# A change to a kernel

A Trainium2 kernel in raw Bass. Each change is traced through the code before it is run; then its result is given, and at the end why.

## The inputs

From the reference program:

~~~python
kernel_name = 'mk_decoder_preln_d4_seqx_r8_a0a6e4'
~~~

The reference program's inputs, by name, type and shape:

~~~text
x: float32 [16, 128, 128]
ctx_1024: float32 [16, 128, 128]
fside_SxS2_0: float32 [128, 128]
L0_attn_W_attn: float32 [128, 384]
L0_attn_W_proj: float32 [128, 128]
L0_xattn_ifgate_w: float32 [16, 384]
L0_xattn_ifgate_b: float32 [16]
L0_xattn_outnorm_w: float32 [128]
L0_ffn_w_gate: float32 [128, 8]
L0_ffn_w_noise: float32 [128, 8]
L0_ffn_Wd: float32 [8, 128, 64]
L0_ffn_bd: float32 [8, 64]
L0_ffn_Wu: float32 [8, 64, 128]
L0_ffn_bu: float32 [8, 128]
L1_attn_rotation_params: float32 [16, 8]
L1_attn_entangle_params: float32 [16, 8]
L1_xattn_ln_g: float32 [128]
L1_xattn_ln_b: float32 [128]
L1_xattn_cln_g: float32 [128]
L1_xattn_cln_b: float32 [128]
L1_xattn_Wq: float32 [128, 1024]
L1_xattn_Wkv: float32 [128, 128]
L1_xattn_Wo: float32 [1024, 128]
L1_xattn_Wff1: float32 [128, 1024]
L1_xattn_Wff2: float32 [512, 128]
L1_ffn_W1: float32 [512, 128]
L1_ffn_b1: float32 [512]
L1_ffn_W2: float32 [128, 512]
L1_ffn_b2: float32 [128]
L1_ffn_scale: float32 []
L2_attn_W_in: float32 [128, 512]
L2_attn_conv_w: float32 [256, 1, 4]
L2_attn_conv_b: float32 [256]
L2_attn_W_x: float32 [256, 96]
L2_attn_W_dt: float32 [64, 256]
L2_attn_b_dt: float32 [256]
L2_attn_A_log: float32 [256, 16]
L2_attn_D_param: float32 [256]
L2_attn_W_out: float32 [256, 128]
L2_xattn_W_q: float32 [128, 1024]
L2_xattn_W_k: float32 [128, 1024]
L2_xattn_W_v: float32 [128, 1024]
L2_xattn_W_out: float32 [1024, 128]
L2_xattn_b_out: float32 [128]
L2_ffn_w_gate: float32 [352, 128]
L2_ffn_w_up: float32 [352, 128]
L2_ffn_w_down: float32 [128, 352]
L3_attn_Wq: float32 [128, 512]
L3_attn_bq: float32 [512]
L3_attn_Wk: float32 [128, 512]
L3_attn_bk: float32 [512]
L3_attn_Wv: float32 [128, 512]
L3_attn_bv: float32 [512]
L3_attn_Wo: float32 [512, 128]
L3_attn_bo: float32 [128]
L3_attn_alpha: float32 [8, 64]
L3_attn_aug_param: float32 [1, 8, 64]
L3_attn_ln_scale: float32 [128]
L3_attn_ln_bias: float32 [128]
L3_xattn_w: float32 [1, 1, 128]
L3_xattn_u: float32 [1, 1, 128]
L3_ffn_gate_w: float32 [14, 128]
L3_ffn_w1: float32 [14, 128, 256]
L3_ffn_b1: float32 [14, 256]
L3_ffn_w2: float32 [14, 256, 128]
L3_ffn_b2: float32 [14, 128]
~~~

## The kernel

This version passes the check below. Parts that the changes do not touch are left out, as marked.

~~~python
from contextlib import ExitStack
import numpy as np
import concourse.bass as bass
from concourse import mybir
from concourse.alu_op_type import AluOpType as ALU
F32 = mybir.dt.float32
BF16 = mybir.dt.bfloat16
U32 = mybir.dt.uint32
I32 = mybir.dt.int32
ACT = mybir.ActivationFunctionType
AX = mybir.AxisListType
P = 128
NB = 16
D = 128
QUAD = 4
NQ = NB // QUAD
TOK = NB * P
QT = QUAD * P
# ... lines 19 to 71 left out
        self.nc, self.G, self.tag, self.stack, self.sems = nc, G, tag, ExitStack(), []
# ... lines 73 to 106 left out
def row_stats(nc, s, src, eps, twice=False):
    HALF = NB // 2
# ... lines 109 to 123 left out
        both, apart, spread, apart2 = (small[:, n, bs] for n in range(4))
# ... lines 125 to 151 left out
def variances(nc, dve, own, done, G, bs, eps, twice, link=None):
    st, both, apart, spread = (G.st[:, bs], *(G.spread[:, n, bs] for n in range(3)))
    link = link or Link(dve, own)
    link.note(nc.vector.tensor_tensor(apart, st[:, :, 0, 1], st[:, :, 1, 1], ALU.subtract))
    link.note(nc.vector.tensor_tensor(both, st[:, :, 0, 1], st[:, :, 1, 1], ALU.add))
    link(nc.vector.tensor_tensor(spread, st[:, :, 0, 2], st[:, :, 1, 2], ALU.add))
    link.note(nc.vector.tensor_scalar(G.mean[:, bs], both, 0.5, None, ALU.mult))
    link(nc.vector.tensor_tensor(apart, apart, apart, ALU.mult))
    link(nc.vector.scalar_tensor_tensor(apart, apart, D / 4, spread, ALU.mult, ALU.add))
    if twice:
        link(nc.vector.tensor_scalar(G.var[:, bs], apart, 1.0 / D, None, ALU.mult))
    nc.vector.tensor_scalar(G.rs[:, bs], apart, 1.0 / D, eps, ALU.mult, ALU.add).then_inc(done, 1)
def scales(nc, pool, own, done, G, bs, eps, twice):
    rs, rs2, var, neg_half = G.rs[:, bs], G.rs2[:, bs], G.var[:, bs], G.neg_half[:, bs]
    power = nc.gpsimd.tensor_tensor(rs, rs, neg_half, ALU.pow)
    if not twice:
        power.then_inc(done, 1)
# ... lines 169 to 175 left out
    nc.gpsimd.tensor_tensor(rs, rs, rs2, ALU.mult).then_inc(done, 1)
def normal(ops, G, b):
    return ops.tensor_scalar(G.xn[:, b, :], G.x[:, b, :], G.mean[:, b:b + 1], G.rs[:, b:b + 1], ALU.subtract, ALU.mult)
def keep_clock(nc, G, bank, n):
    for _ in range(n):
        nc.tensor.matmul(G.ps[:, bank, :], G.ident_bf[:], G.mask_kq_bf[:].unsqueeze(1).broadcast_to([P, 4, P]), start=True, stop=True)
class Ahead:
    def __init__(self, nc, G, s, first=NB - QUAD, twice=False, eps=1e-5):
        self.nc, self.G, self.first, self.twice, self.eps = nc, G, first, twice, eps
# ... lines 185 to 187 left out
        G.begun = self
    def stats(self, b):
        self.nc.vector.bn_stats(self.G.st[:, b, :, :].rearrange("p a c -> p (a c)"), self.G.x[:, b, :]).then_inc(self.seen, 1)
    def variances(self, dve):
        dve.wait_ge(self.seen, self.first)
        variances(self.nc, dve, self.own, self.ready, self.G, slice(0, self.first), self.eps, self.twice)
# ... lines 194 to 196 left out
    def apply(self, eng, ops, n):
        eng.wait_ge(self.scaled, 1)
        for b in range(self.applied, self.applied + n):
            normal(ops, self.G, b)
        self.applied += n
# ... lines 202 to 210 left out
class Rest:
    def __init__(self, nc, G, s, begun):
        self.nc, self.G, self.first, self.applied, self.twice, self.eps = nc, G, begun.first, begun.applied, begun.twice, begun.eps
# ... lines 214 to 216 left out
    def variances(self, dve):
        variances(self.nc, dve, self.own, self.ready, self.G, self.bs, self.eps, self.twice)
# ... lines 219 to 221 left out
    def share(self, b, me):
        return (b % QUAD == QUAD - 1) == bool(me)
# ... lines 224 to 236 left out
    def __init__(self, nc, G, s, weights, banks, gT=None, bT=None):
        self.nc, self.G, self.weights, self.banks, self.gT, self.bT = nc, G, weights, banks, gT, bT
        self.spent, G.spent = G.spent, []
        for handle in G.cleared:
            nc.release_semaphore(handle)
        G.cleared = []
        begun, G.begun = G.begun, None
# ... lines 244 to 251 left out
        nc, G = self.nc, self.G
# ... lines 253 to 259 left out
        nc, G = self.nc, self.G
        act.wait_ge(self.turned, q + 1)
        dst, bank = G.xnT[:, q * QUAD:(q + 1) * QUAD, :], heads4(G.ps[:, self.banks[q], :])
# ... lines 263 to 268 left out
def layernorm(nc, G, tag, weights, src=None, outT=None, eps=1e-5, gT=None, bT=None, also=None, also_act=None,
              also_pool=None, also_pe=None, fetch=None, more=(), twice=False):
# ... lines 271 to 273 left out
        src, begun, G.begun = (lambda b: G.x[:, b, :]), G.begun, None
    first, G.started = not G.started, True
    spent, G.spent = G.spent, []
    for handle in G.cleared:
        nc.release_semaphore(handle)
    G.cleared = []
# ... lines 280 to 364 left out
        self.ahead, self.beside, self.bias_ready = ahead, beside, bias_ready
def wide_attention(nc, G, cfg, gT=None, bT=None):
    U, DV, HALF = 2, 64, 4
    STEPS = NB * U
# ... lines 369 to 372 left out
    with Scope(nc, G, cfg.tag) as s:
# ... lines 374 to 390 left out
        ahead = Ahead(nc, G, s) if cfg.ahead else None
        names = [name for name, *_ in cfg.proj]
        engine = {name: eng for name, _, _, _, eng in cfg.proj}
# ... lines 394 to 429 left out
        def _(pe):
# ... lines 431 to 448 left out
            def scores(D):
                b, u = D // U, D % U
                pe.wait_ge(q_set, U * b + u + 1)
                pe.wait_ge(k_set, U * b + u + 1 if own else b + 1)
# ... lines 453 to 469 left out
            def times_v(D):
                b, u = D // U, D % U
                pe.wait_ge(copied, 2 * D + 2)
                pe.wait_ge(v_set, U * b + u + 1 if own else b + 1)
# ... lines 474 to 486 left out
            def finish(b):
                pe.wait_ge(o_copied, U * (b + 1))
# ... lines 489 to 547 left out
        def _(act):
# ... lines 549 to 553 left out
            def exponentials(D, n):
# ... lines 555 to 561 left out
                ins.then_inc(exped, 1)
# ... lines 563 to 591 left out
        def _(dve):
            def maximum(D, n):
# ... lines 594 to 597 left out
                if cfg.bias:
                    values = biased[:, D % 2, n, :]
                    nc.vector.tensor_tensor(values, S_of(D, n), cfg.bias(D % U, n), ALU.add).then_inc(bias_added, 1)
# ... lines 601 to 606 left out
            def invert(D, n):
                dve.wait_ge(exped, 2 * D + n + 1)
                after(dve, normed, 2 * (D - 2) + n + 1)
                nc.vector.reciprocal(recip[:, D % 2, n, :], row_sum[:, D % 2, n, :]).then_inc(inverted, 1)
            def add(b):
                dve.wait_ge(out_made, b + 1)
                if cfg.b_out is not None and b % QUAD == 0:
                    dve.wait_ge(x_ready, b // QUAD + 1)
                nc.vector.tensor_tensor(G.x[:, b, :], G.x[:, b, :], ring("out", b)[:, 0:P], ALU.add).then_inc(added, 1)
                if ahead:
                    dve.wait_ge(added, b + 1)
                    ahead.stats(b)
# ... lines 619 to 679 left out
def narrow_attention(nc, G, tag, w=None, q_scale=None, prepare=None):
    H, DH, U, VP = 16, 8, 2, 32
    SCALE = DH ** -0.5
    STEPS = NB * U
    projected = w is not None
# ... lines 685 to 688 left out
    first, G.started = not G.started, True
    with Scope(nc, G, tag) as s:
# ... lines 691 to 711 left out
        ahead = Ahead(nc, G, s, twice=not projected)
        DONE = OUT_LAG + U * ahead.first
        Q, K, V, E = (slice(n * P, (n + 1) * P) for n in range(4))
# ... lines 715 to 728 left out
        def _(pe):
# ... lines 730 to 752 left out
            def turn(t):
                if projected:
                    pe.wait_ge(evened, t + 1)
                else:
                    pe.wait_ge(exped, t + 1)
# ... lines 758 to 783 left out
            def finish(b):
# ... lines 785 to 790 left out
                else:
                    pe.wait_ge(o_copied, U * (b + 1))
# ... lines 793 to 802 left out
            if projected:
                project(0)
                pe.wait_ge(consts, 1)
                keep_clock(nc, G, O_BANK, 4)
            else:
                lead.tensor(pe, 1)
                keep_clock(nc, G, X_BANK, 10)
            for t in range(STEPS + OUT_LAG + 1):
                b, s_ = at(t)
                if t < STEPS:
                    scores(t)
                if not projected and t < OUT_LAG:
                    keep_clock(nc, G, X_BANK, 5)
# ... lines 816 to 821 left out
                if T_LAG <= t < STEPS + T_LAG:
# ... lines 823 to 825 left out
                if V_LAG <= t < STEPS + V_LAG:
# ... lines 827 to 830 left out
                if 0 <= v < STEPS and v % U == U - 1:
                    finish(v // U)
        @block.scalar
        def _(act):
            def take(b):
# ... lines 836 to 838 left out
                after(act, scored, U * (b - 1))
# ... lines 840 to 842 left out
                after(act, summed, U * (b - 3))
                heads = G.ps[:, X_BANK, V].rearrange("p (i j d) -> p j i d", i=4, j=4)
                nc.scalar.copy(v_heads[:, b % 4], heads).then_inc(p_taken, 1)
            def take_o(t):
                b, s_ = at(t)
                if projected:
                    if s_ == U - 1:
# ... lines 850 to 862 left out
            for t in range(STEPS + V_LAG + 1):
                b, s_ = at(t)
                if t < STEPS:
# ... lines 866 to 873 left out
                    ins.then_inc(exped, 1)
# ... lines 875 to 880 left out
                if V_LAG <= t < STEPS + V_LAG:
                    take_o(t - V_LAG)
        @block.vector
        def _(dve):
            def sums(t):
                dve.wait_ge(exped, t + 1)
# ... lines 887 to 900 left out
            def add(b):
                dve.wait_ge(out_made, b + 1)
                nc.vector.tensor_tensor(G.x[:, b, :], G.x[:, b, :], G.ps[:, X_BANK, E], ALU.add).then_inc(added, 1)
            def seen(b):
                dve.wait_ge(added, b + 1)
                ahead.stats(b)
                if b + 1 == ahead.first:
                    ahead.variances(dve)
# ... lines 909 to 917 left out
            if projected:
# ... lines 919 to 923 left out
                lead.rest.variances(dve)
            else:
# ... lines 926 to 928 left out
                lead.rest.variances(dve)
# ... lines 930 to 932 left out
            for t in range(STEPS + OUT_LAG + 1):
                b, s_ = at(t)
                if t < STEPS:
                    dve.wait_ge(scored, t + 1)
                    after(dve, exped, t - 1)
                    nc.vector.tensor_reduce(neg_max[:, t % 2, :], by_head(S_of(t), 8), AX.X, ALU.max, negate=True).then_inc(maxed, 1)
                if projected and 1 <= t < STEPS + 1:
                    sums(t - 1)
                if projected and t < 2:
                    lead.rest.late(dve, nc.vector, 0, t + 1 + t)
# ... lines 943 to 949 stand in the diff
                    dve.wait_ge(turned, v + 1)
                    after(dve, summed, v - 1)
                    if projected:
                        nc.vector.tensor_tensor(probsT[:, v % 2, :, :], by_head(T_all, 8),
                                                G.c["decay"].unsqueeze(1).broadcast_to([P, 8, P]), ALU.mult).then_inc(copied, 1)
                    else:
                        nc.vector.tensor_copy(probsT[:, v % 2, :, :], by_head(T_all, 8)).then_inc(copied, 1)
                v = t - OUT_LAG
# ... lines 958 to 963 stand in the diff
            def keys(b):
# ... lines 965 to 967 left out
                else:
                    lead.wait(pool, b)
                    source = G.xnT[:, b, :]
                after(pool, scored, U * (b - 1))
# ... lines 972 to 975 left out
                if not projected:
                    after(pool, summed, U * (b - 3))
# ... lines 978 to 985 left out
            for t in range(STEPS + OUT_LAG + 1):
                b, s_ = at(t)
                if projected and 0 < t <= STEPS:
# ... lines 989 to 998 left out
                if t > DONE and ahead.applied < ahead.first:
                    ahead.apply(pool, nc.gpsimd, 2)
# ... lines 1001 to 1011 left out
class Wkv:
    SCANS, PIECES = 4, 8
    def __init__(self, nc, G, s):
        self.nc, self.G, self.w = nc, G, G.w["l3_rwkv"]
# ... lines 1016 to 1030 left out
        nc, G = self.nc, self.G
# ... lines 1032 to 1037 left out
        quad = slice(t // 4 * QUAD, (t // 4 + 1) * QUAD)
# ... lines 1039 to 1042 left out
    def decay(self, pool):
        nc, keep = self.nc, self.keep
        for rows in (self.ek, self.ekv):
            nc.gpsimd.memset(rows[:, :, 0:1], 0.0)
            nc.gpsimd.memset(rows[:, :, 1 + P:2 + P], 0.0)
        link = Link(pool, self.zeroed)
        link(nc.gpsimd.memset(keep[:], 0.0))
        link(nc.gpsimd.memset(keep[:, :, 1:1 + P], 1.0))
        pool.wait_ge(self.ew_set, 1)
        flat = keep[:].rearrange("p b t -> p (b t)")
        nc.gpsimd.tensor_scalar(flat, flat, self.ew[:, 0:1], None, ALU.mult)
    def gpsimd(self, pool, t, wait_keys):
        nc, G = self.nc, self.G
        if t == 0:
            self.decay(pool)
# ... lines 1058 to 1099 left out
        quad = slice(q * QUAD, (q + 1) * QUAD)
# ... lines 1101 to 1103 left out
        quad = slice(q * QUAD, (q + 1) * QUAD)
# ... lines 1105 to 1125 left out
    LAST = NQ - 1
# ... lines 1127 to 1131 left out
        ahead = Ahead(nc, G, s)
# ... lines 1133 to 1163 left out
            def add(q):
                dve.wait_ge(out_made, q + 1)
                x = G.x[:, q * QUAD:(q + 1) * QUAD, :]
                nc.vector.tensor_tensor(x, x, heads4(G.ps[:, OUT[q % 2], :]), ALU.add).then_inc(added, 1)
                dve.wait_ge(added, q + 1)
# ... lines 1169 to 1205 left out
        self.nc, self.G, self.w = nc, G, G.w["l2_mamba"]
# ... lines 1207 to 1218 left out
        nc, G = self.nc, self.G
# ... lines 1220 to 1222 left out
        nc, G, TAPS = self.nc, self.G, self.TAPS
# ... lines 1224 to 1229 left out
        nc, G = self.nc, self.G
# ... lines 1231 to 1234 left out
        nc, G, w, NS = self.nc, self.G, self.w, self.NS
# ... lines 1236 to 1251 left out
        nc, G = self.nc, self.G
# ... lines 1253 to 1285 left out
        ahead = Ahead(nc, G, s)
# ... lines 1287 to 1405 left out
            def add(q):
                dve.wait_ge(out_made, q + 1)
                dve.wait_ge(biased, q + 1)
                x = G.x[:, q * QUAD:(q + 1) * QUAD, :]
                nc.vector.tensor_tensor(x, x, heads4(G.ps[:, OUT[q % 2], :]), ALU.add).then_inc(added, 1)
# ... lines 1411 to 1472 left out
def top_two(nc, dve, own, G, logits, top8, work, gates, n, nb=NB, link=None):
# ... lines 1474 to 1494 left out
def l0_mlstm_and_moe(nc, G):
    wm = G.w["l0_moe"]
    E, CH = 8, 4
    w = G.w["l0_mlstm"]
    H, DH, CAP, EPS = 8, 16, 15.0, 5e-5
# ... lines 1500 to 1502 left out
    with Scope(nc, G, "l0_mlstm") as s:
# ... lines 1504 to 1518 left out
        decay = s.sb("decay", [P, 2, H, P])
# ... lines 1520 to 1525 left out
        (prepared, gates_made, gates_set, logs_set, own, own_pool, rows_set, floor_set, cols_turned,
         cols_set, spread, high_set, high_taken, split_set, q_ready, e_made, s_made, exped, multiplied, summed, o_copied,
         o_turned, o_read, squared, ms_set, rrms_set, evened, added, half_set) = (s.sem(n) for n in (
             "prepared", "gates_made", "gates_set", "logs_set", "own", "own_pool", "rows_set",
             "floor_set", "cols_turned", "cols_set", "spread", "high_set", "high_taken", "split_set", "q_ready",
             "e_made", "s_made", "exped", "multiplied", "summed", "o_copied", "o_turned", "o_read", "squared", "ms_set", "rrms_set",
# ... lines 1532 to 1546 left out
        (n_ready, n_scaled, n_normed, n_turned, n_stored, rated, less_set, less_exped, picked_set, gates_turned, gates_stored,
         m_blank, split3, made, relued, m_multiplied, out_made, m_added, c_normed, c_turned, c_stored) = (s.sem(n) for n in (
             "n_ready", "n_scaled", "n_normed", "n_turned", "n_stored", "rated", "less_set", "less_exped", "picked_set", "gates_turned",
# ... lines 1550 to 1552 left out
        def prepare(dve):
# ... lines 1554 to 1557 left out
            wg = w["wg"].rearrange("p (a g h) -> p a g h", a=3, g=2)
            fourfold = lambda a: a.unsqueeze(2).broadcast_to([P, 2, 4, H])
            steps = lambda a: a.rearrange("p g (k c) -> p g k c", c=40)[:, :, :, 0:H]
            nc.vector.tensor_copy(steps(wq[:]), fourfold(wg[:, 0, :, :]))
            nc.vector.tensor_tensor(steps(wkv[:]), fourfold(wg[:, 1, :, :]), fourfold(wg[:, 2, :, :]), ALU.add)
# ... lines 1563 to 1577 left out
        layernorm(nc, G, "l0_mlstm", "l0_mlstm", more=("ctxT", "ctx1", "l0_moe", "l1_xattn"), also=prepare)
        ahead = Ahead(nc, G, s)
# ... lines 1580 to 1586 stand in the diff
        def _(pe):
            for gate in (1, 0):
                for k in range(4):
                    for weights_of, tokens in ((wq, G.xnT), (wkv, G.ctxT)):
                        for j in range(4):
                            mm = nc.tensor.matmul(G.ps[32 * j:32 * j + 32, G_BANK[gate], 0:P], weights_of[:, gate, 32 * k:32 * k + 32], tokens[:, 4 * j + k, :],
                                                  start=k == 0 and weights_of is wq, stop=k == 3 and weights_of is wkv, skip_group_check=True)
                mm.then_inc(gates_made, 1)
# ... lines 1595 to 1600 stand in the diff
                                          q_pair[rows, b, :, :], start=True, stop=True)
                if b == NB - 2:
# ... lines 1603 to 1612 stand in the diff
                    nc.tensor.matmul(G.ps[:, R_BANK, :], G.ident_bf[:], G.mask_kq_bf[:].unsqueeze(1).broadcast_to([P, 4, P]),
                                     start=True, stop=True)
            score(0)
            pe.wait_ge(gates_set, 1)
            keep_clock(6)
# ... lines 1618 to 1627 left out
            for part in range(2):
                for n in range(2):
                    keep_clock(2)
# ... lines 1631 to 1633 left out
            keep_clock(4)
            pe.wait_ge(floor_set, 1)
            nc.tensor.transpose(G.ps[:, 6, 0:P], floor_row[:], G.c["ident"]).then_inc(cols_turned, 1)
            def exponents(b):
                if b == 0:
                    pe.wait_ge(split_set, 2)
                after(pe, exped, b)
# ... lines 1641 to 1672 left out
            def turn_tokens(q):
                pe.wait_ge(n_normed, QUAD * (q + 1))
                pe.wait_ge(gates_stored, q)
                for j in range(QUAD):
                    mm = nc.tensor.transpose(G.ps[:, N_BANK, j * P:(j + 1) * P], G.xn[:, q * QUAD + j, :], G.c["ident"])
# ... lines 1678 to 1684 stand in the diff
            def turn_gates(q):
# ... lines 1686 to 1692 left out
            def make(q, c):
                pe.wait_ge(n_stored, q + 1)
                pe.wait_ge(gates_stored, q + 1)
                if (q, c) == (0, 0):
                    pe.wait_ge(exped, NB)
# ... lines 1698 to 1700 left out
                nc.tensor.matmul(G.ps[:, bank, :], wm["wd"][:, c * P:(c + 1) * P], G.xnT[:, quad(q), :], start=True, stop=True)
                nc.tensor.matmul(G.ps[:, bank + 1, :], spread3[:, c * P:(c + 1) * P], gatesT3[:, q % 2, :], start=True, stop=True)\
                  .then_inc(made, 1)
            def give(q):
                pe.wait_ge(m_multiplied, CH * (q + 1))
                after(pe, m_added, q)
                for j in range(QUAD):
                    tok = slice(j * P, (j + 1) * P)
                    for c in range(CH):
                        nc.tensor.matmul(G.ps[:, Y_BANK, tok], gated[:, q % 2, c, tok], wm["wu"][:, c * P:(c + 1) * P],
# ... lines 1711 to 1721 left out
            for b in range(NB):
                exponents(b)
# ... lines 1724 to 1729 stand in the diff
            turn_gates(0)
            for q in range(NQ):
# ... lines 1732 to 1740 left out
                if q + 1 < NQ:
                    rate(q + 1)
# ... lines 1743 to 1747 left out
        def _(act):
# ... lines 1749 to 1776 left out
            def take_tokens(q):
                act.wait_ge(n_turned, q)
                nc.scalar.copy(G.xnT[:, quad(q), :], heads4(G.ps[:, N_BANK, :])).then_inc(n_stored, 1)
            for b in range(NB):
                act.wait_ge(e_made, b + 1)
                after(act, multiplied, b - 1)
                nc.scalar.activation(decay[:, b % 2, :, :].rearrange("p (k h) t -> p k (h t)", k=2), G.ps[:, 0:2, :],
                                     ACT.Exp).then_inc(exped, 1)
# ... lines 1785 to 1788 left out
            def exponentials(q):
                act.wait_ge(less_set, q + 1)
# ... lines 1791 to 1796 left out
            def relu(q, c):
                act.wait_ge(made, CH * q + c + 1)
                after(act, m_multiplied, CH * q + c - 1)
                nc.scalar.activation(hidden[:, c % 2, :], G.ps[:, M_BANK[c % 2], :], ACT.Relu, bias=wm["bd"][:, c:c + 1])\
# ... lines 1801 to 1824 left out
        def _(dve):
# ... lines 1826 to 1867 left out
            def spreads(q):
                link.catch()
                variances(nc, dve, own, n_ready, G, quad(q), 1e-5, False, link)
            def normals(q):
                dve.wait_ge(n_scaled, q + 1)
# ... lines 1873 to 1882 stand in the diff
            def share(q):
                dve.wait_ge(less_exped, q + 1)
                link(nc.vector.tensor_tensor(gates[:], gates[:], weight[:], ALU.mult))
                link(nc.vector.tensor_reduce(total[:], gates[:], AX.X, ALU.add))
                link(nc.vector.reciprocal(total[:], total[:]))
                link(nc.vector.tensor_scalar(total[:], total[:], 0.5, None, ALU.mult))
                link(nc.vector.tensor_tensor(gates[:], gates[:], along(total[:], [P, QUAD, E]), ALU.mult))
                after(dve, gates_turned, q)
                for n in range(2):
                    link(nc.vector.tensor_copy(gates3[:, :, n, :], gates[:]))
                    link(nc.vector.tensor_tensor(gates[:], gates[:], gates3[:, :, n, :], ALU.subtract))
                nc.vector.tensor_copy(gates3[:, :, 2, :], gates[:]).then_inc(picked_set, 1)
# ... lines 1895 to 1899 left out
            def add(q):
                dve.wait_ge(out_made, q + 1)
                nc.vector.tensor_tensor(G.x[:, quad(q), :], G.x[:, quad(q), :], heads4(G.ps[:, Y_BANK, :]), ALU.add).then_inc(m_added, 1)
                dve.wait_ge(m_added, q + 1)
# ... lines 1904 to 1915 stand in the diff
                dve.wait_ge(s_made, b + 1)
                after(dve, summed, b - 1)
# ... lines 1918 to 1932 stand in the diff
            normals(1)
# ... lines 1934 to 1940 left out
            choose(1)
            close(PAIRS - 4)
            share(1)
            close(PAIRS - 3)
            spreads(2)
# ... lines 1946 to 1952 left out
            choose(2)
            close(PAIRS - 2)
            share(2)
            close(PAIRS - 1)
            spreads(3)
# ... lines 1958 to 1963 left out
            choose(3)
            for b in range(NB)[quad(0)]:
                ahead.stats(b)
            share(3)
# ... lines 1968 to 1970 left out
            for c in range(CH):
# ... lines 1972 to 1975 left out
                if c == 1:
                    ahead.variances(dve)
            ahead.apply(dve, nc.vector, 8)
# ... lines 1979 to 1982 left out
        def _(pool):
            nc.gpsimd.memset(minus_half[:], -0.5).then_inc(half_set, 1)
            for q in range(NQ):
# ... lines 1986 to 1990 left out
                nc.gpsimd.tensor_tensor(q_pair[:, quad(q), :, :], G.xnT[:, quad(q), :].unsqueeze(2).broadcast_to([P, QUAD, 2, P]),
# ... lines 1992 to 2018 left out
def l2_mamba(nc, G, kept):
# ... lines 2020 to 2024 left out
    LAST = NQ * NS - 1
# ... lines 2026 to 2031 left out
    with Scope(nc, G, "l2_mamba") as s:
# ... lines 2033 to 2054 left out
        XD_BANK, DT_BANK, OUT_BANK, BC_BANK = 6, 6, 6, 7
        lead = Lead(nc, G, s, "l2_mamba", (4, 5, 4, 5))
        ahead = Ahead(nc, G, s)
# ... lines 2058 to 2068 left out
        def _(pe):
            def convolve(q, half, tap):
# ... lines 2071 to 2075 left out
                mm = nc.tensor.matmul(bank4(X_BANK[half])[:, :, back:], w_conv[:, half, tap, :],
                                      G.xnT[:, q * QUAD:(q + 1) * QUAD, 0:P - back], start=back == 0, stop=tap == 0)
                if tap == 0:
                    mm.then_inc(conv_made, 1)
            def z_branch(q, half):
# ... lines 2081 to 2084 left out
                nc.tensor.matmul(G.ps[:, X_BANK[half], :], w["w_in"][:, (2 + half) * P:(3 + half) * P],
                                 G.xnT[:, q * QUAD:(q + 1) * QUAD, :], start=True, stop=True).then_inc(z_made, 1)
            def x_bc(q, half):
                pe.wait_ge(xc_set, 2 * q + 2 - half)
                mm = nc.tensor.matmul(G.ps[0:3 * M, BC_BANK, :], w_bc[:, half, :, :].rearrange("p n m -> p (n m)"),
# ... lines 2090 to 2092 left out
            def x_step(q):
                for half in range(2):
                    mm = nc.tensor.matmul(G.ps[:, XD_BANK, :], w["w_x"][:, half * P:(half + 1) * P], xc[:, half, :, :],
                                          start=half == 0, stop=half == 1)
                mm.then_inc(xd_made, 1)
            def take_high(q, n):
                pe.wait_ge(high_set, 2 * q + n + 1)
                nc.tensor.matmul(G.ps[0:3 * M, BC_BANK, :], minus[:, n, :], high[:, n, :], start=False, stop=n == 1,
# ... lines 2101 to 2143 left out
            keep_clock(nc, G, 5, 5)
# ... lines 2145 to 2149 left out
            keep_clock(nc, G, 4, 6)
            x_bc(0, 1)
            x_bc(0, 0)
            x_step(0)
# ... lines 2154 to 2158 left out
            spread_c(0)
            for t in range(LAST + 1):
# ... lines 2161 to 2166 stand in the diff
                    add_state(t - 2, 0)
                if n >= 3 or (n == 0 and q > 0):
# ... lines 2169 to 2184 left out
                if q + 1 < NQ:
# ... lines 2186 to 2189 left out
                    if n == 10:
# ... lines 2191 to 2197 stand in the diff
                    if n == 13:
                        take_high(q + 1, 1)
# ... lines 2200 to 2207 stand in the diff
                act.wait_ge(conv_made, 2 * q + 2 - half)
# ... lines 2209 to 2218 left out
            def take_high(q, n):
# ... lines 2220 to 2223 left out
                nc.scalar.copy(high[:, n, :], G.ps[0:3 * M, BC_BANK, :]).then_inc(high_set, 1)
            def take_bc(q):
                act.wait_ge(high_taken, 2 * q + 2)
                after(act, c_made, NS * (q - 1))
                nc.scalar.copy(bc3[:, q % 2, :], G.ps[0:3 * M, BC_BANK, :]).then_inc(bc_set, 1)
            def take_xd(q):
                act.wait_ge(xd_made, q + 1)
                after(act, dt_made, 2 * q)
                after(act, out_made, 2 * (q - 1))
                nc.scalar.copy(xd, G.ps[:, XD_BANK, :]).then_inc(xd_copied, 1)
# ... lines 2234 to 2237 left out
            def decay(t, half):
                q, n = at(t)
                act.wait_ge(tanh_set, 2 * q + half + 1)
                after(act, (h0_set, h1_set)[half], t)
                nc.scalar.activation(bank4(DA_BANK[half])[:, :, 1:], th[:, q % 2, half, :, 1:], ACT.Exp,
                                     scale=a_scale[:, half, n:n + 1], bias=a_bias[:, half, n:n + 1]).then_inc((dA0_set, dA1_set)[half], 1)
            def copy_b(t):
                if both_on_dve(t):
                    return
                act.wait_ge(b_made, t + 1)
                after(act, dBx1_pool, pool_fed(t) - 1)
                nc.scalar.copy(b_sb[:, pool_fed(t) % 2, :, :], bank4(B_BANK)).then_inc(b_copied, 1)
# ... lines 2250 to 2259 left out
            take_xd(0)
# ... lines 2261 to 2264 left out
            copy_b(0)
            act.wait_ge(zeroed, 1)
            decay(0, 0)
# ... lines 2268 to 2283 stand in the diff
                if n == 2:
                    branch_z(q, 1)
                    branch_z(q, 0)
                if q + 1 < NQ:
                    if n in (6, 9):
# ... lines 2289 to 2296 stand in the diff
        def _(dve):
# ... lines 2298 to 2326 left out
            def scan(t, half):
                if half == 0:
                    dve.wait_ge(dBx0_set, t + 1)
                elif both_on_dve(t):
# ... lines 2331 to 2346 left out
            def add(q):
                dve.wait_ge(out_made, 2 * (q + 1))
                x = G.x[:, q * QUAD:(q + 1) * QUAD, :]
                nc.vector.tensor_tensor(x, x, bank4(OUT_BANK), ALU.add).then_inc(added, 1)
# ... lines 2351 to 2353 left out
            lead.rest.variances(dve)
# ... lines 2355 to 2362 left out
            for t in range(LAST + 1):
# ... lines 2364 to 2382 left out
                    ahead.stats(QUAD * (q - 1) + n - 11)
# ... lines 2384 to 2391 stand in the diff
                ahead.stats(b)
# ... lines 2393 to 2421 left out
def fp4(nc, link, src, out, work, small, done):
# ... lines 2423 to 2435 left out
    v.tensor_tensor(out, blocks(scaled), along(scale, [P, n, FP4]), ALU.mult).then_inc(done, 1)
def l2_ffn_and_l3(nc, G):
    wf, w, we = G.w["l2_ffn"], G.w["l3_attn"], G.w["l3_moe"]
    I, IC = 352, [(0, 128), (128, 128), (256, 96)]
    H, DH, CH = 8, 64, 4
    E, EC = 14, 2
    LAST = NQ - 1
    with Scope(nc, G, "l23") as s:
# ... lines 2444 to 2454 left out
        x_step = h_step[:, 0:QT]
        xqT = s.sb("xqT", [P, QT])
        decay = s.sb("decay", [P, CH])
# ... lines 2458 to 2477 left out
        both, apart, spread, mean, ve, rs = (small[:, n, :] for n in range(6))
# ... lines 2479 to 2496 left out
        nothing = s.sb("nothing", [P, D])
# ... lines 2498 to 2520 left out
        (own, blank, dec_set, q_made, q_set, qk_set, s_made, s_copied, s_turned, shifted, exped, p_set, p_turned, p_copied,
         v_made, p_made, v_set, fed_set, aug_set, prod_set, o_set, out_made, out_copied, keep_set, var_ready, rstd, applied, added) = (s.sem(n) for n in (
             "own", "blank", "dec_set", "q_made", "q_set", "qk_set", "s_made", "s_copied", "s_turned", "shifted", "exped", "p_set",
# ... lines 2524 to 2528 left out
        (m_turned, m_copied, rated, less_max, e_exped, gates_set, gates_turned, gates_copied, h1_made, gelued, y_made, summed,
# ... lines 2530 to 2532 left out
        G.stored = True
# ... lines 2534 to 2550 left out
        quad = lambda q: slice(q * QUAD, (q + 1) * QUAD)
# ... lines 2552 to 2555 left out
        def _(sp):
            def load_rows(q):
                sp.wait_ge(scattered, 16 * 2 * QUAD * (q + 1))
                after(sp, rows_up, GROUPS * (q - 1))
                if q == 0:
                    sp.wait_ge(s_made, NQ)
# ... lines 2562 to 2592 left out
        def _(pe):
# ... lines 2594 to 2692 left out
            def attend(q):
# ... lines 2694 to 2705 left out
                mm.then_inc(s_made, 1)
# ... lines 2707 to 2749 left out
            def rate(q):
                pe.wait_ge(m_copied, q + 1)
                after(pe, less_max, q)
                after(pe, biased, q - 1)
                if q == 0:
                    pe.wait_ge(G.loaded["l3_moe"], 16)
                for j in range(QUAD):
                    mm = nc.tensor.matmul(G.ps[:, B_BANK, j * E:(j + 1) * E], G.xnT[:, q * QUAD + j, :], we["gate"], start=True, stop=True)
                mm.then_inc(rated, 1)
# ... lines 2759 to 2838 left out
            rate(1)
# ... lines 2840 to 2845 left out
            for n in range(PAIRS * NQ):
# ... lines 2847 to 2857 left out
                if n in (6, 17):
                    rate(2 + n // 17)
# ... lines 2860 to 2864 left out
        def _(act):
# ... lines 2866 to 2880 left out
            def take_attended(q):
                act.wait_ge(t_turned, q + 1)
                nc.scalar.copy(G.xnT[:, quad(q), :], heads4(G.ps[:, N_BANK, :])).then_inc(t_copied, 1)
# ... lines 2884 to 2893 left out
            def receptance(q):
                act.wait_ge(shift_set, q + 1)
                after(act, r_added, q)
                for j in range(QUAD):
                    b = q * QUAD + j
                    ins = nc.scalar.activation(r[:, j, :], G.x[:, b, :], ACT.Sigmoid, bias=shift[:, b:b + 1], scale=G.rs[:, b:b + 1])
                ins.then_inc(r_set, 1)
            def attend(q):
# ... lines 2902 to 2904 left out
                    nc.scalar.activation(aug[:, c, :], q_sb[:, c, :], ACT.Sigmoid, scale=w["aug"][:, c:c + 1]).then_inc(aug_set, 1)
# ... lines 2906 to 2913 stand in the diff
                    take_hidden(q + 1)
# ... lines 2915 to 2918 left out
                for c in range(CH):
# ... lines 2920 to 2930 left out
                    if c >= 2 and q + 2 < NQ:
# ... lines 2932 to 2939 stand in the diff
            def exponentials(q):
# ... lines 2941 to 2947 left out
            def choose(q, m):
                if m == 0:
                    act.wait_ge(owners_set, q + 1)
                    act.reg_load(numbers, owners[0:1, q, :])
                after(act, y_made, PAIRS * (q - 1) + (FIXED + m) // 2 + 1)
                e = act.snap(numbers[m], min_val=0, max_val=E - 1)
                nc.scalar.copy(chosen[:, m, :], we["experts"][:, bass.ds(e * X, X)]).then_inc(chosen_set, 1)
# ... lines 2955 to 2963 left out
            nc.scalar.activation(decay[:], w["alpha"], ACT.Sigmoid).then_inc(dec_set, 1)
# ... lines 2965 to 2978 left out
                silu(1, j)
# ... lines 2980 to 2985 stand in the diff
                attend(q)
            act.wait_ge(G.loaded["l3_moe"], 16)
            exponentials(1)
            receptance(LAST - 1)
            take_out(LAST)
            for n in range(PAIRS * NQ):
# ... lines 2992 to 2998 left out
                if n == 12:
                    receptance(LAST)
                if n % PAIRS < MORE:
                    choose(n // PAIRS, n % PAIRS)
        @block.vector
        def _(dve):
            link = Link(dve, own)
            def constants():
                dve.wait_ge(dec_set, 1)
                dve.wait_ge(blank, 6)
                link(nc.vector.tensor_scalar(fresh[:], decay[:], -1.0, 1.0, ALU.mult, ALU.add))
                for c in range(CH):
                    link.note(nc.vector.tensor_scalar(keep[:, c, :, :], keep[:, c, :, :], decay[:, c:c + 1], None, ALU.mult))
# ... lines 3012 to 3029 left out
            def scale_up(out_, scaled, scale, done):
                nc.vector.tensor_tensor(out_, blocks(scaled), along(scale, [P, scale.shape[1], FP4]), ALU.mult).then_inc(done, 1)
            def round_x(f):
# ... lines 3033 to 3037 left out
                find_steps(x_scaled[:], x_step)
                add_steps(x_scaled[:], x_step)
                take_steps_off(x_scaled[:], x_step, x_evened)
# ... lines 3041 to 3060 left out
            def add_down(f):
# ... lines 3062 to 3064 left out
                spreads(f, t_ready)
# ... lines 3066 to 3081 left out
            def apply(q):
                dve.wait_ge(rstd, q + 1)
                for j in range(QUAD):
                    nc.vector.tensor_scalar(out[:, q % 2, j, :], out[:, q % 2, j, :], mean[:, j:j + 1], rs[:, j:j + 1],
                                            ALU.subtract, ALU.mult).then_inc(applied, 1)
            def spreads(q, ready):
                for b in range(NB)[quad(q)]:
                    link.note(nc.vector.bn_stats(G.st[:, b, :, :].rearrange("p a c -> p (a c)"), G.x[:, b, :]))
                link.catch()
                variances(nc, dve, own, ready, G, quad(q), 1e-5, False, link)
            def attended_spreads(q):
                dve.wait_ge(added, q + 1)
                spreads(q, r_ready)
            def received_spreads(q):
                dve.wait_ge(r_added, q + 1)
                spreads(q, m_ready)
# ... lines 3098 to 3106 left out
            def shares(q):
                dve.wait_ge(exped, q + 1)
# ... lines 3109 to 3126 left out
            def below_max(q):
                dve.wait_ge(rated, q + 1)
# ... lines 3129 to 3176 left out
            def receive(q):
                dve.wait_ge(r_set, q + 1)
                link(nc.vector.tensor_tensor(r[:], r[:], G.wkv_rows[:, quad(q), :], ALU.mult))
                nc.vector.tensor_tensor(G.x[:, quad(q), :], G.x[:, quad(q), :], r[:], ALU.add).then_inc(r_added, 1)
# ... lines 3181 to 3219 left out
            lead.rest.variances(dve)
# ... lines 3221 to 3232 left out
            for q in range(NQ):
# ... lines 3234 to 3252 left out
                if q == LAST:
# ... lines 3254 to 3263 stand in the diff
                if f + 1 < NQ:
# ... lines 3265 to 3296 left out
                if 0 < q < LAST:
                    apply(q - 1)
            receive(2)
# ... lines 3300 to 3304 left out
            for n in range(PAIRS * NQ):
# ... lines 3306 to 3315 left out
                if n == 6:
                    apply(LAST)
# ... lines 3318 to 3329 left out
                if n == 13:
                    receive(3)
# ... lines 3332 to 3355 left out
        def _(pool):
# ... lines 3357 to 3401 left out
            def receive(q):
                pool.wait_ge(r_set, q + 1)
                link(nc.gpsimd.tensor_tensor(r[:], r[:], G.wkv_rows[:, quad(q), :], ALU.mult))
                nc.gpsimd.tensor_tensor(G.x[:, quad(q), :], G.x[:, quad(q), :], r[:], ALU.add).then_inc(r_added, 1)
# ... lines 3406 to 3536 left out
        G = State()
        def sb(name, shape, dt=F32):
            return stack.enter_context(nc.sbuf_tensor(name, shape, dt))
        G.x = sb("x", [P, NB, D])
        G.xn = sb("xn", [P, NB, D])
        G.xnT = sb("xnT", [P, NB, P])
        G.ctxT = sb("ctxT", [P, NB, P])
        G.ctx1_flat = sb("ctx1", [P, NB * 8 * 17 + 16])
        G.ctx1 = G.ctx1_flat[:, 0:NB * 8 * 17].rearrange("p (b k) -> p b k", b=NB)
        G.odd_at = G.ctx1_flat[:, 0:TOK]
        G.wkv = sb("wkv", [P, NB, P])
        G.wkv_rows = G.ctxT
        G.aps, G.out = aps, out
        G.st = sb("st", [P, NB, 2, 3])
        G.spread = sb("spread", [P, 3, NB])
        G.mean, G.rs, G.rs2, G.var, G.neg_half = (sb(name, [P, NB]) for name in ("mean", "rs", "rs2", "var", "neg_half"))
        G.ones = sb("ones", [P, 512])
        G.ident_bf = sb("ident_bf", [P, P], BF16)
        G.rows3_bf = sb("rows3_bf", [P, 32], BF16)
        G.mask_qk_bf = sb("mask_qk_bf", [P, P], BF16)
        G.mask_kq_bf = sb("mask_kq_bf", [P, P], BF16)
# ... lines 3558 to 3571 left out
        G.c = G.w["const"]
        G.c["ones_row"] = G.ones[0:1, 0:P]
        G.ps = stack.enter_context(nc.psum_tensor("ps", [P, 8, 512], F32))
# ... lines 3575 to 3581 left out
def constants():
# ... lines 3583 to 3587 left out
    decay = np.where(back >= 0, values[np.clip(back, 0, P - 1)], 0.0)
# ... lines 3589 to 3681 left out
~~~

## The check

Each version is built for the chip and then run in the instruction-level simulator with its race detector on. The run must end, and the outputs must be finite and agree with the reference within bounds. A version can fail by a data race, a semaphore race, a deadlock, NaN or inf, wrong values, a read of memory that it has not written, or a refusal by the build. The simulator fills memory that was never written with NaN and refuses most reads of bytes that still belong to an earlier tile.

## Change 1, to the kernel above

~~~diff
--- before.py
+++ after.py
@@ -943,7 +943,7 @@
                 if projected and t == 0:
                     lead.rest.late(dve, nc.vector, 0, 2)
                 done = t - OUT_LAG
-                if projected and 0 <= done < STEPS and done % U == U - 1:
+                if projected and t < STEPS and 0 <= done < STEPS and done % U == U - 1:
                     add(done // U)
                 if T_LAG <= t < STEPS + T_LAG:
                     v = t - T_LAG
@@ -958,6 +958,8 @@
                 if 0 <= v < STEPS and v % U == U - 1:
                     if not projected:
                         normalize(v // U)
+                    elif t >= STEPS:
+                        add(v // U)
                     seen(v // U)
         @block.gpsimd
         def _(pool):
@@ -1580,7 +1582,7 @@
         c_mean, c_rs, c_rstd, c_stats, c_scales = row_stats(nc, s, lambda b: context[:, b, :, :], 1e-5)
         E_BANK, S_BANK, O_BANK, R_BANK, G_BANK = (0, 1), (2, 3, 4, 5), 6, 7, (6, 7)
         M_BANK, Y_BANK, N_BANK, C_BANK = (0, 2), 4, 5, 7
-        l_at = lambda q: G.ps[:, 2 if q == 0 else 6, 2 * P:2 * P + QUAD * E]
+        l_at = lambda q: G.ps[:, 1 if q == 0 else 6, 2 * P:2 * P + QUAD * E]
         quad = lambda q: slice(q * QUAD, (q + 1) * QUAD)
         block = s.block()
         @block.tensor
@@ -1595,6 +1597,8 @@
             def score(b):
                 pe.wait_ge(q_ready, b // QUAD + 1)
                 after(pe, multiplied, b)
+                if b == NB - 1:
+                    pe.wait_ge(n_stored, 1)
                 for r in range(4):
                     rows = slice(32 * r, 32 * r + 32)
                     mm = nc.tensor.matmul(G.ps[:, S_BANK[r], 0:2 * P], G.ctxT[rows, b, :],
@@ -1603,10 +1607,6 @@
                     pe.wait_ge(n_normed, QUAD)
                     for j in range(QUAD):
                         mm = nc.tensor.transpose(G.ps[:, 4 + j // 2, (2 + j % 2) * P:(3 + j % 2) * P], G.xn[:, j, :], G.c["ident"])
-                if b == NB - 1:
-                    pe.wait_ge(n_stored, 1)
-                    for j in range(QUAD):
-                        mm = nc.tensor.matmul(l_at(0)[:, j * E:(j + 1) * E], G.xnT[:, j, :], wm["wg"], start=True, stop=True)
                 mm.then_inc(s_made, 1)
             def keep_clock(n):
                 for _ in range(n):
@@ -1678,7 +1678,10 @@
                 mm.then_inc(n_turned, 1)
             def rate(q):
                 pe.wait_ge(n_stored, q + 1)
-                pe.wait_ge(less_set, q)
+                if q == 0:
+                    pe.wait_ge(exped, NB)
+                else:
+                    pe.wait_ge(less_set, q)
                 for j in range(QUAD):
                     mm = nc.tensor.matmul(l_at(q)[:, j * E:(j + 1) * E], G.xnT[:, q * QUAD + j, :], wm["wg"], start=True, stop=True)
                 mm.then_inc(rated, 1)
@@ -1724,6 +1727,8 @@
                 if b > 0:
                     times_v(b - 1)
                     score(b)
+                if b == NB - 1:
+                    rate(0)
                 if b > 1:
                     turn(b - 2)
             times_v(NB - 1)
@@ -1873,10 +1878,7 @@
                 for b in range(NB)[quad(q)]:
                     normal(nc.vector, G, b).then_inc(n_normed, 1)
             def choose(q):
-                if q == 0:
-                    dve.wait_ge(s_made, NB)
-                else:
-                    dve.wait_ge(rated, q)
+                dve.wait_ge(rated, q + 1)
                 link(nc.vector.tensor_copy(logits[:].rearrange("p b e -> p (b e)"), l_at(q)))
                 top_two(nc, dve, own, G, logits[:], top8[:], work[:], gates[:], E, QUAD, link)
                 nc.vector.tensor_tensor(less[:], logits[:], along(top8[:, :, 0], [P, QUAD, E]), ALU.subtract).then_inc(less_set, 1)
@@ -1904,12 +1906,6 @@
             for b in range(NB):
                 if b == NB - 3:
                     normals(0)
-                if b == NB - 2:
-                    dve.wait_ge(s_made, b + 1)
-                    nc.vector.tensor_copy(G.xnT[:, quad(0), :].rearrange("p (n b) t -> p n (b t)", n=2), G.ps[:, 4:6, 2 * P:4 * P])\
-                      .then_inc(n_stored, 1)
-                if b == NB - 1:
-                    choose(0)
                 if b >= 4 and b % 2 == 0:
                     normalize((b - 4) // 2)
                 dve.wait_ge(exped, b + 1)
@@ -1918,15 +1914,21 @@
                 nc.vector.tensor_tensor(weights[:, b % 2, :, :].rearrange("p (r i) t -> p r (i t)", r=4), G.ps[:, 2:6, 0:2 * P],
                                         decay[:, b % 2, :, :].rearrange("p (r i) t -> p r (i t)", r=4), ALU.mult)\
                   .then_inc(multiplied, 1)
+                if b == NB - 4:
+                    spreads(0)
+                if b == NB - 2:
+                    nc.vector.tensor_copy(G.xnT[:, quad(0), :].rearrange("p (n b) t -> p n (b t)", n=2), G.ps[:, 4:6, 2 * P:4 * P])\
+                      .then_inc(n_stored, 1)
+                if b == NB - 1:
+                    choose(0)
                 if b >= 5 and b % 2 == 1:
                     moments((b - 5) // 2)
+                if b == NB - 1:
+                    share(0)
                 if b >= 9 and b % 2 == 1:
                     close((b - 9) // 2)
-                if b == 11:
-                    spreads(0)
                 if b > 1:
                     normal_context(b - 2)
-            share(0)
             spreads(1)
             normalize(PAIRS - 2)
             gate(0, 0)
@@ -2161,6 +2163,8 @@
                 q, n = at(t)
                 if t < LAST:
                     spread_b(t + 1)
+                if n == 12 and q + 1 < NQ:
+                    x_step(q + 1)
                 if t < 2:
                     lead.tensor(pe, 2 + t)
                 if n == 3:
@@ -2191,7 +2195,6 @@
                         x_bc(q + 1, 1)
                     if n == 11:
                         x_bc(q + 1, 0)
-                        x_step(q + 1)
                     if n == 12:
                         take_high(q + 1, 0)
                         steps(q + 1, 0)
@@ -2200,8 +2203,10 @@
                         steps(q + 1, 1)
             for t, half in ((LAST - 1, 1), (LAST, 0), (LAST, 1)):
                 add_state(t, half)
+            keep_clock(nc, G, BC_BANK, 3)
             project_out(NQ - 1, 0)
             project_out(NQ - 1, 1)
+            keep_clock(nc, G, BC_BANK, 6)
         @block.scalar
         def _(act):
             def branch_x(q, half):
@@ -2268,16 +2273,18 @@
             copy_c(0)
             for t in range(LAST + 1):
                 q, n = at(t)
+                if t < LAST:
+                    copy_b(t + 1)
+                decay(t, 1)
                 if q + 1 < NQ:
                     if n in (12, 13):
                         take_high(q + 1, n - 12)
                     if n == 14:
                         take_bc(q + 1)
                 if t < LAST:
-                    copy_b(t + 1)
-                decay(t, 1)
-                if t < LAST:
                     decay(t + 1, 0)
+                    if n == 12 and q + 1 < NQ:
+                        take_xd(q + 1)
                     copy_c(t + 1)
                 if t < 2:
                     lead.scalar(act, 2 + t)
@@ -2289,8 +2296,6 @@
                         branch_x(q + 1, {6: 1, 9: 0}[n])
                     if n in (7, 9):
                         tangent_x({7: 1, 9: 0}[n])
-                    if n == 11:
-                        take_xd(q + 1)
                     if n in (12, 13):
                         tanh(q + 1, n - 12)
         @block.vector
@@ -2384,8 +2389,9 @@
                 if q + 1 < NQ:
                     if n == 8:
                         branch_x(q + 1, 1)
+            ahead.variances(dve)
             gated(NQ - 1)
-            ahead.variances(dve)
+            ahead.apply(dve, nc.vector, 6)
             add(NQ - 1)
             dve.wait_ge(added, NQ)
             for b in range(NB - QUAD, NB):
@@ -2906,8 +2912,8 @@
                 act.wait_ge(s_made, q + 1)
                 nc.scalar.copy(s_row[:], G.ps[0:H, S_BANK, :]).then_inc(s_copied, 1)
                 if q == LAST:
+                    receptance(q - 2)
                     take_tokens(0)
-                    receptance(q - 2)
                 act.wait_ge(shifted, q + 1)
                 nc.scalar.activation(probs[:], probs[:], ACT.Exp, scale=DH ** -0.5).then_inc(exped, 1)
                 if q < LAST:
@@ -2932,8 +2938,6 @@
                         silu(q + 2, c - 1)
                 if q + 2 < NQ:
                     silu(q + 2, 3)
-                if q == LAST - 1:
-                    receptance(0)
             def take_tokens(q):
                 act.wait_ge(m_turned, q + 1)
                 nc.scalar.copy(G.xnT[:, quad(q), :], heads4(G.ps[:, M_BANK, :])).then_inc(m_copied, 1)
@@ -2980,6 +2984,8 @@
             act.wait_ge(keep_set, 1)
             for q in range(NQ):
                 take_attended(q)
+                if q == LAST:
+                    receptance(0)
                 take_q(q)
                 if q > 0:
                     take_out(q - 1)
@@ -3254,10 +3260,10 @@
                     received_here(0)
                 if q == LAST:
                     stats(q - 1)
+                    receive(1)
                 subtract_top(q)
                 if q == LAST:
                     below_max(0)
-                    receive(1)
                 if 0 < q < LAST:
                     stats(q - 1)
                 shares(q)
~~~

### Trace

**Step 1. Inventory.**
- 943/958, narrow attention, vector: when `projected`, the `add` calls with `t >= STEPS` move behind the `turned` copy. They touch `G.x`, `X_BANK` columns E, `out_made`, `added`.
- 1580: `l_at(0)` goes from bank 2 to bank 1, columns 256 to 287.
- 1595/1603: `score(15)` waits `n_stored` before its matmuls, and its logits matmuls go.
- 1678/1724: `rate(0)` now exists, waits `exped` 16, and is called at b == 15.
- 1873: `choose(q)` waits `rated` q + 1.
- 1904/1918: the `xnT` copy, `choose(0)`, `spreads(0)` and `share(0)` move inside the vector loop.
- 2161/2191: `x_step(q+1)` moves from n == 11 to early n == 12 (bank 6, `xc`, `xd_made`).
- 2200: `keep_clock` 3 and 6 on bank 7.
- 2268/2289: on ACT, `copy_b` and `decay(t, 1)` go first, and `take_xd` moves to n == 12.
- 2384: `ahead.variances` goes before `gated`; new `ahead.apply(dve, nc.vector, 6)` writes `G.xn` blocks 0 to 5.
- 2906/2932/2980: `receptance(1)` goes before `take_tokens(0)`; `receptance(0)` goes after `take_attended(3)`.
- 3254: vector `receive(1)` goes before `subtract_top(3)`.

**Step 2. Narrow attention adds.** STEPS is 32. The two conditions split the same blocks: odd `done` with t < 32 uses the old place, and with t >= 32 uses `elif t >= STEPS: add(v // U)`, where `v = t - OUT_LAG` equals `done`. No block is added twice or skipped. `seen(b)` still comes after and waits `added` b + 1. Could the delay form a cycle? The `turned` wait now ahead of the add belongs to `t - T_LAG`, whose transpose the tensor queue issues before `finish` in the same trip. The old tail also needed both. The bodies around `turn` and `finish` are partly left out, but no printed line makes that turn wait for this add.

**Step 3. Bank 1 for the first logits.** E_BANK is (0, 1), and ACT reads `G.ps[:, 0:2, :]` for every b. Can `rate(0)` write bank 1 under that read? It waits `exped` 16, incremented by the exponential of b = 15 itself. No exponents follow b = 15. The next printed user of bank 1 is `make(0, 0)` through `bank + 1`. It waits `gates_stored` 1, which descends from `share(0)` and so from the logits copy in `choose(0)`. The logits are read before they are overwritten.

**Step 4. Tail of the mLSTM loop by hand.**
- Vector b = 13: `normals(0)`, then multiply, so `multiplied` is 14.
- Tensor `score(14)`: waits `multiplied` 14, writes banks 2 to 5 columns 0 to 255, waits `n_normed` 4, transposes into banks 4 and 5 columns 256 to 511, and the last transpose makes `s_made` 15.
- Vector b = 14: waits `exped` 15 and `s_made` 15, multiplies (15), then copies out and makes `n_stored` 1. The removed `dve.wait_ge(s_made, b + 1)` is the same wait still ahead of the multiply, so the transposes are covered.
- Tensor b = 15: exponents(15), times_v(14), then `score(15)` with `multiplied` 15 and `n_stored` 1. The PSUM page requires writes and reads of one bank and quadrant to be kept apart; the `n_stored` wait now precedes the score matmuls into banks 4 and 5.
- ACT b = 15 needs `e_made` 16 and `multiplied` 14, both available, so `exped` reaches 16.
- `rate(0)` has `n_stored` 1 and `exped` 16, so `rated` is 1.
- Vector b = 15: multiply, then `choose(0)` waits `rated` 1. Nothing before `rate(0)` on the tensor queue needs work behind `choose(0)` that the old `s_made` 16 wait did not also need.

**Step 5. Counts of `rated` and `less_set`.** Calls are now rate(0), and rate(1) to rate(3) from `rate(q + 1)`. Each increments once, and `choose(q)` waits q + 1. rate(1) still waits `less_set` 1. `n_stored` is 1 from the vector engine, then ACT's `take_tokens`. The numbers agree.

**Step 6. `spreads(0)` and `share(0)`.** `close(1)`, covering blocks 2 and 3, runs at b = 11; `spreads(0)` now runs at b = 12, before `normals(0)` at 13. `share(0)` waits `less_exped` 1 ahead of `close(3)` and `normal_context(13)`. Could ACT need those before `exponentials(0)`? ACT's call order at 1801 to 1824 is left out. The printed lines show no such dependency. Between `choose(0)` and `share(0)` only `moments` intervenes, and `gates` is not named there.

**Step 7. Mamba `x_step`.** It has no wait of its own and relies on `x_bc(q+1, 0)` waiting `xc_set`. It now comes later on the same tensor queue, after the same waits, with only the remaining n = 11 work and `spread_b` between. Bank 6 is also DT and OUT. `steps(q+1, 0)` follows later in n = 12. ACT `take_xd` waits `xd_made` q + 2, which x_step supplies, and it precedes `tanh(q+1, 0)` in that trip.

**Step 8. ACT order at n = 12 to 14.** `copy_b(t+1)` needs `b_made` t + 2, from the first call of the tensor trip. `decay(t, 1)` needs scan t - 1, and `decay(t+1, 0)` needs `h0_set` t + 1, whose B row was spread one trip earlier. Neither needs the tensor engine's `take_high` or `steps` of this trip, so the tensor wait on `high_set` ends. At n = 14 `take_bc` still precedes trip 15, where the next quad's `spread_b` first needs it.

**Step 9. Clock matmuls on bank 7.** The printed readers of BC_BANK are `take_high` and `take_bc` for quads up to 3. The last was in trip n = 14 of quad 2, and `spread_b` of quad 3 needs the resulting `bc3`. Bank 7 is idle at the tail. Operands are bf16 constants and the output is 512 fp32 columns, one bank.

**Step 10. The new apply.** Statistics run to `QUAD * (q - 1) + n - 11`, giving block 11 at q = 3, n = 14, so `seen` reaches 12 before `variances`. `apply` waits `scaled` 1, covering pool's `G.rs` and, through `ready`, `G.mean`. It reads `G.x` 0 to 5, while `add(3)` writes blocks 12 to 15. Is `G.xn` free? The lead's last transposes are in trips 0 and 1; no other printed mamba line names it. `self.applied` becomes 6, and `Rest` takes `begun.applied`. Pool lines 2393 to 2421 are left out, so its order and any share of its own are unseen.

**Step 11. Layer 3 receptance.** `r` is single. receptance(0) makes `r_set` 1, pool or vector receives it (`r_added` 1), and receptance(1) waits `after(act, r_added, 1)`. Could vector `received_here(0)` block ACT before receptance(0)? ACT first needs `t_turned` 4. `take_hidden(q + 1)` in trip q suggests quad 3's rows are finished in trip 2, ahead of it; the vector lines are partly left out. Next, `receive(1)` waits `r_set` 2, from ACT after `s_made` 4, not after `shifted` 4. So `subtract_top(3)` behind it causes no cycle, and `take_tokens(0)`, needed by `below_max(0)`, follows receptance(1) freely.

**Step 12. Weighing.** No printed line yields a race, count error or cycle. The remaining exposure is in unseen lines: ACT's order before `exponentials(0)`, pool's part in mamba's ahead work, and the `r_set` chain. The riskiest new access is the write of `l_at(0)` in bank 1 beside the exponentials' read; `pe.wait_ge(exped, NB)` closes it. The forecast is a pass.

Verdict before the run: it passes the check (chance of passing: 77 in 100).

### Result

The version passed the check.

## Why change 1 passed

A near version failed with a data race:

~~~text
PsumBankConflict: PSUM bank conflict (core 0): PE WRITE(ps) and the earlier DVE READ(ps) both use PSUM bank 4, partitions 0-31, and nothing orders them: the earlier instruction is DVE instruction #354 and engine PE is only synchronized with DVE instructions through #353.
Prior Instruction I-3752 : DVE TensorCopy out=[dt.float32@xnT_set:[[2048, 128], [1, 512]]] in=[dt.float32@ps_set+2304:[[4096, 128], [512, 2], [1, 256]]]  update:S[l0_mlstm_n_stored]++1
[cut]
~~~

From that version to this one:

~~~diff
--- before.py
+++ after.py
@@ -1598,4 +1598,6 @@
                 pe.wait_ge(q_ready, b // QUAD + 1)
                 after(pe, multiplied, b)
+                if b == NB - 1:
+                    pe.wait_ge(n_stored, 1)
                 for r in range(4):
                     rows = slice(32 * r, 32 * r + 32)
~~~

The change moves the `G.xnT` copy out of `G.ps[:, 4:6, 2 * P:4 * P]` from before the b = 14 multiply to after it. `score(15)` writes `S_BANK` (2, 3, 4, 5), columns 0 to 255, and its `after(pe, multiplied, b)` waits for `multiplied` 15. In the old order that count came after the copy on the vector queue, so it covered the copy. In the new order it does not. The added `pe.wait_ge(n_stored, 1)` ahead of the row loop does, because the copy itself increments `n_stored`.

The near version lacks exactly that wait. Its message names the DVE TensorCopy that increments `l0_mlstm_n_stored`, reading from element 2304 = 4 × 512 + 256, that is bank 4, column 256. PE is synchronized only through #353, and the copy is #354; #353 is likely the multiply. The PE write is not named, but is likely a matmul of `score(15)`.

The columns are disjoint. The rule, from the message and from the Trainium skill's PSUM page, is that two engines must be ordered on a shared bank and 32-partition quadrant, whatever the bytes. The chip was not run.

The trace in hindsight. The forecast was right. Step 4 decided it: it placed the copy behind the b = 14 multiply and closed banks 4 and 5 with "the `n_stored` wait now precedes the score matmuls". The near run shows that wait is needed. 

Step 12 ranked the bank 1 logits write as the riskiest access; the near run points to banks 4 and 5 instead, though the bank 1 closure by `pe.wait_ge(exped, NB)` also holds.

Steps 2, 6, 10 and 11 rested partly on left-out lines: the `turn` and `finish` bodies, ACT's order before `exponentials(0)`, pool's share of the ahead work, and the `r_set` chain, where step 11 guessed from `take_hidden(q + 1)`. The pass settles these doubts for the simulator only.

To carry over. When a PSUM read moves behind the instruction whose increment the next writer of that bank waits for, check that something still orders the writer behind the read, such as a wait, directly or through another engine, for the read's own increment or that of a later compute instruction on the same engine, even if the columns differ.
